# Finer-grained scheduling of the prologue, the operand build, the softmax endings and the norm bounds

A Trainium2 kernel in raw Bass for eight cores, reviewed for correctness before it was run.

## The reference

~~~python
import numpy as np
import jax
import jax.numpy as jnp
def _softmax(x, axis=-1):
    return jax.nn.softmax(x, axis=axis)
def _gelu(x):
    return jax.nn.gelu(x, approximate=True)
def _silu(x):
    return jax.nn.silu(x)
def _sigmoid(x):
    return jax.nn.sigmoid(x)
def _layernorm(x, axis=-1, eps=1e-5):
    m = jnp.mean(x, axis=axis, keepdims=True)
    v = jnp.var(x, axis=axis, keepdims=True)
    return (x - m) / jnp.sqrt(v + eps)
def _scatter_add(tgt, idx, src, axis=0):
    return tgt.at[idx].add(src)
def _segment_sum(src, seg, n):
    return jax.ops.segment_sum(src, seg, n)
kernel_name = 'mk_prb_d1_jaxref_2048_d7b596'
def setup_inputs(seed: int = 0):
    np.random.seed(seed)
    _w = jnp.asarray
    def _L0_attn_setup():
        import jax, jax.numpy as jnp
        import numpy as np
        B, S, D = (2, 2048, 2048)
        N_HEADS, N_KV_HEADS = (16, 4)
        HEAD_DIM = D // N_HEADS
        def _apply_rope(xh, positions):
            Dh = xh.shape[-1]
            half = Dh // 2
            freqs = 1.0 / 10000.0 ** (jnp.arange(half, dtype=jnp.float32) / half)
            angles = positions[:, None].astype(jnp.float32) * freqs[None, :]
            cos, sin = (jnp.cos(angles), jnp.sin(angles))
            xp = xh.reshape(*xh.shape[:-1], half, 2)
            x0, x1 = (xp[..., 0], xp[..., 1])
            r0 = x0 * cos - x1 * sin
            r1 = x0 * sin + x1 * cos
            return jnp.stack([r0, r1], axis=-1).reshape(xh.shape)
        key = jax.random.key(seed)
        ks = jax.random.split(key, 5)
        x = jax.random.normal(ks[0], (B, S, D), dtype=jnp.float32)
        W_q = jax.random.normal(ks[1], (D, D), dtype=jnp.float32) * 0.02
        W_k = jax.random.normal(ks[2], (D, N_KV_HEADS * HEAD_DIM), dtype=jnp.float32) * 0.02
        W_v = jax.random.normal(ks[3], (D, N_KV_HEADS * HEAD_DIM), dtype=jnp.float32) * 0.02
        W_o = jax.random.normal(ks[4], (D, D), dtype=jnp.float32) * 0.02
        return {'x': x, 'W_q': W_q, 'W_k': W_k, 'W_v': W_v, 'W_o': W_o}
    _L0_attn_in = _L0_attn_setup()
    def _L0_ffn_setup():
        import jax, jax.numpy as jnp
        import numpy as np
        HIDDEN = 2048
        INTER = 8192
        B, S = (4, 1024)
        def _qmatmul(x, w_int8, scale):
            y = jnp.einsum('bsh,ho->bso', x, w_int8.astype(x.dtype))
            return y * scale
        key = jax.random.key(seed)
        ks = jax.random.split(key, 7)
        x = jax.random.normal(ks[0], (B, S, HIDDEN), dtype=jnp.float32)
        w_gate = jax.random.randint(ks[1], (HIDDEN, INTER), -128, 128, dtype=jnp.int32).astype(jnp.int8)
        w_up = jax.random.randint(ks[2], (HIDDEN, INTER), -128, 128, dtype=jnp.int32).astype(jnp.int8)
        w_down = jax.random.randint(ks[3], (INTER, HIDDEN), -128, 128, dtype=jnp.int32).astype(jnp.int8)
        s_gate = jax.random.uniform(ks[4], (INTER,), dtype=jnp.float32) * 0.02 + 0.001
        s_up = jax.random.uniform(ks[5], (INTER,), dtype=jnp.float32) * 0.02 + 0.001
        s_down = jax.random.uniform(ks[6], (HIDDEN,), dtype=jnp.float32) * 0.02 + 0.001
        return {'x': x, 'w_gate': w_gate, 'w_up': w_up, 'w_down': w_down, 's_gate': s_gate, 's_up': s_up, 's_down': s_down}
    _L0_ffn_in = _L0_ffn_setup()
    _d = {
        "L0_attn_x": _L0_attn_in["x"],
        "L0_attn_W_q": _L0_attn_in["W_q"],
        "L0_attn_W_k": _L0_attn_in["W_k"],
        "L0_attn_W_v": _L0_attn_in["W_v"],
        "L0_attn_W_o": _L0_attn_in["W_o"],
        "L0_ffn_w_gate": _L0_ffn_in["w_gate"],
        "L0_ffn_w_up": _L0_ffn_in["w_up"],
        "L0_ffn_w_down": _L0_ffn_in["w_down"],
        "L0_ffn_s_gate": _L0_ffn_in["s_gate"],
        "L0_ffn_s_up": _L0_ffn_in["s_up"],
        "L0_ffn_s_down": _L0_ffn_in["s_down"],
    }
    _x0 = _d["L0_attn_x"]
    _d["L0_attn_x"] = jax.random.normal(jax.random.fold_in(jax.random.key(seed), 1), (8, 2048, 2048), dtype=_x0.dtype)
    del _x0
    return _d
def reference(L0_attn_x, L0_attn_W_q, L0_attn_W_k, L0_attn_W_v, L0_attn_W_o, L0_ffn_w_gate, L0_ffn_w_up, L0_ffn_w_down, L0_ffn_s_gate, L0_ffn_s_up, L0_ffn_s_down):
    def _L0_attn_ref(x, W_q, W_k, W_v, W_o):
        import jax, jax.numpy as jnp
        import numpy as np
        B, S, D = (2, 2048, 2048)
        N_HEADS, N_KV_HEADS = (16, 4)
        HEAD_DIM = D // N_HEADS
        def _apply_rope(xh, positions):
            Dh = xh.shape[-1]
            half = Dh // 2
            freqs = 1.0 / 10000.0 ** (jnp.arange(half, dtype=jnp.float32) / half)
            angles = positions[:, None].astype(jnp.float32) * freqs[None, :]
            cos, sin = (jnp.cos(angles), jnp.sin(angles))
            xp = xh.reshape(*xh.shape[:-1], half, 2)
            x0, x1 = (xp[..., 0], xp[..., 1])
            r0 = x0 * cos - x1 * sin
            r1 = x0 * sin + x1 * cos
            return jnp.stack([r0, r1], axis=-1).reshape(xh.shape)
        b, s, d = x.shape
        positions = jnp.arange(s)
        rep = N_HEADS // N_KV_HEADS
        Q = (x @ W_q).reshape(b, s, N_HEADS, HEAD_DIM).transpose(0, 2, 1, 3)
        K = (x @ W_k).reshape(b, s, N_KV_HEADS, HEAD_DIM).transpose(0, 2, 1, 3)
        V = (x @ W_v).reshape(b, s, N_KV_HEADS, HEAD_DIM).transpose(0, 2, 1, 3)
        Qr = _apply_rope(Q, positions)
        K_rep = jnp.tile(K, (1, rep, 1, 1))
        V_rep = jnp.tile(V, (1, rep, 1, 1))
        Kr = _apply_rope(K_rep, positions)
        scores = jnp.einsum('bhqd,bhkd->bhqk', Qr, Kr) / HEAD_DIM ** 0.5
        weights = jax.nn.softmax(scores, axis=-1)
        out = jnp.einsum('bhqk,bhkd->bhqd', weights, V_rep)
        out = out.transpose(0, 2, 1, 3).reshape(b, s, d)
        return out @ W_o
    def _L0_ffn_ref(x, w_gate, w_up, w_down, s_gate, s_up, s_down):
        import jax, jax.numpy as jnp
        import numpy as np
        HIDDEN = 2048
        INTER = 8192
        B, S = (4, 1024)
        def _qmatmul(x, w_int8, scale):
            y = jnp.einsum('bsh,ho->bso', x, w_int8.astype(x.dtype))
            return y * scale
        gate = jax.nn.silu(_qmatmul(x, w_gate, s_gate))
        up = _qmatmul(x, w_up, s_up)
        fuse = gate * up
        return _qmatmul(fuse, w_down, s_down)
    x = L0_attn_x
    xn = _layernorm(x, axis=-1)
    x = x + _L0_attn_ref(xn, L0_attn_W_q, L0_attn_W_k, L0_attn_W_v, L0_attn_W_o) + _L0_ffn_ref(xn, L0_ffn_w_gate, L0_ffn_w_up, L0_ffn_w_down, L0_ffn_s_gate, L0_ffn_s_up, L0_ffn_s_down)
    return x
~~~

## The kernel before

This version passed the check below.

Parts that the change does not touch are left out, as marked.

~~~python
import contextlib
import math
import numpy as np
import concourse.bass as bass
import concourse.mybir as mybir
from concourse.bass_utils import run_bass_kernel_spmd
F32 = mybir.dt.float32
BF16 = mybir.dt.bfloat16
I8 = mybir.dt.int8
AF = mybir.ActivationFunctionType
ALU = mybir.AluOpType
AX = mybir.AxisListType
S = 2048
D = 2048
H = 16
G = 4
DC = 16
HB = 8
NT = 4
TS = 512
IC = 64
NP = 2
RING = 7
WO_RING = 6
CH = 4
UNITS = 96
LEAD = 80
LAST = 87 * 56 - 28
STEPS = 263
NEG_CBOUND = -1.02 / (2.0 * math.sqrt(128.0))
INV_SQRT_HD = 1.0 / math.sqrt(128.0)
W11, W22, WS2, WS5, WS6, WS7, WS1 = range(7)
X11, X22, XP1, XM3, XM4, XP6, XP7 = range(7)
class Sem:
    def __init__(self, h):
        self.h = h
        self.n = 0
def build_program():
    nc = bass.Bass("TRN2", target_bir_lowering=False)
    dt = nc.dram_tensor
    x_nat = dt("x_nat", [S, D], F32, kind="ExternalInput").ap()
    xTd = dt("xT", [D, S], F32, kind="ExternalInput").ap()
    wqd = dt("wq", [H, 128, DC, 128], F32, kind="ExternalInput").ap()
    wkd = dt("wk", [G, 128, DC, 128], F32, kind="ExternalInput").ap()
    wvd = dt("wv", [128, DC, 512], F32, kind="ExternalInput").ap()
    wod = dt("wo", [DC, 128, DC, 128], F32, kind="ExternalInput").ap()
    wgd = dt("wg8", [IC // 2, 128, 6, HB, 128], I8, kind="ExternalInput").ap()
    wud = dt("wu8", [IC // 2, 128, 6, HB, 128], I8, kind="ExternalInput").ap()
    wdd = dt("wd8", [CH * HB, 128, 6, HB, 128], I8, kind="ExternalInput").ap()
    sgd = dt("sg", [128, IC], F32, kind="ExternalInput").ap()
    sud = dt("su", [128, IC], F32, kind="ExternalInput").ap()
    sdd = dt("sd", [128, DC], F32, kind="ExternalInput").ap()
    cosd = dt("cosT", [128, S], F32, kind="ExternalInput").ap()
    sind = dt("sinT", [128, S], F32, kind="ExternalInput").ap()
    idd = dt("ident", [128, 128], F32, kind="ExternalInput").ap()
    outd = dt("outT", [D, S], F32, kind="ExternalOutput").ap()
    xscr = dt("xn_scr", [2, 128, DC, TS], BF16).ap()
    qscr = dt("q_scr", [H, NT, 128, TS], BF16).ap()
    kscr = dt("k_scr", [G, 128, S], BF16).ap()
# ... lines 60 to 63 left out
    def wait(eng, *tokens):
        for tok in tokens:
            if tok is None:
                continue
            sem, val = tok
            if val > 0 and waited[eng].get(id(sem), 0) < val:
                waited[eng][id(sem)] = val
                streams[eng].append(lambda e, h=sem.h, v=val: e.wait_ge(h, v))
    stack = contextlib.ExitStack()
    with stack:
        mksem = lambda name: Sem(stack.enter_context(nc.semaphore(name)))
        done_by = {"t": mksem("s_t"), "v": mksem("s_v"), "s": mksem("s_s"), "g": mksem("s_g")}
        def op(eng, build):
            sem = done_by[eng]
            sem.n += 1
            streams[eng].append(lambda e, b=build, h=sem.h: b(e).then_inc(h, 1))
            return (sem, sem.n)
        def dma(eng, lane, build):
            lane.n += 16
            streams[eng].append(lambda e, b=build, h=lane.h: b(e).then_inc(h, 16))
            return (lane, lane.n)
        def mm(out, lhsT, rhs, start, stop):
            streams["t"].append(lambda t, o=out, l=lhsT, r=rhs, a=start, z=stop: t.matmul(
                o, l, r, start=a, stop=z, skip_group_check=True))
        def mm_last(out, lhsT, rhs, start, stop):
# ... lines 89 to 103 left out
        KB = 1024
# ... lines 105 to 124 left out
        wv_sb = place("wv_sb", [128, DC, 512], BF16, a_r[0] + 48 * KB)
        xn = [place("xn%d" % i, [128, DC, TS], BF16, a_r[1] + 16 * KB * i) for i in range(NT)]
        cos_sb = [place("cos_sb%d" % i, [128, TS], F32, a_kv + 4 * KB * i) for i in range(NT)]
        sin_sb = [place("sin_sb%d" % i, [128, TS], F32, a_kv + 4 * KB * i + 2 * KB) for i in range(NT)]
# ... lines 129 to 175 left out
        ps_s = stack.enter_context(nc.psum_tensor("ps_s", [128, 2, 512], F32))
        ps_av = stack.enter_context(nc.psum_tensor("ps_av", [128, 512], F32))
        ps_m = stack.enter_context(nc.psum_tensor("ps_m", [128, 512], F32))
# ... lines 179 to 274 left out
        x_loaded = [None] * 16
        def load_x(i):
            wait("y", x_free[i % 4])
            x_loaded[i] = dma("y", l_x[i % 4], lambda y, b=i % 4, r=i * 128: y.dma_start(
                x_t[b][:], x_nat[r:r + 128, :]))
        for i in range(4):
            load_x(i)
        cs_loaded = [None] * NT
        def load_cs(t):
# ... lines 284 to 326 left out
        def ln_transpose(i, halves):
            t, sub = i // 4, i % 4
            wait("t", rows_ready[i])
            for half in range(2):
                b = t_turn[0] % 2
                t_turn[0] += 1
                wait("t", t_free[b])
                for k in range(8):
                    done = op("t", lambda t_, bb=b, kk=k, d=half * 8 + k, q=i % 4: t_.transpose(
                        ps_t[bb][:, kk, :], xn_tm[q][:, d * 128:d * 128 + 128], ident[:]))
                eng = halves[half]
                wait(eng, done)
                dst = xn[t][:, half * 8:half * 8 + 8, sub * 128:sub * 128 + 128]
                if eng == "v":
                    t_free[b] = op("v", lambda v, d=dst, bb=b: v.tensor_copy(d, ps_t[bb][:]))
                else:
                    t_free[b] = op("s", lambda s, d=dst, bb=b: s.activation(d, ps_t[bb][:], AF.Copy))
                cols_ready[i][half] = t_free[b]
            rows_free[i % 4] = done
            if i % 4 == 3 and t >= NP:
                for a in range(4):
                    wait("y", *cols_ready[4 * t + a])
                spilled[t - NP] = dma("y", l_spill[t - NP], lambda y: y.dma_start(xscr[t - NP], xn[t][:]))
        spilled = [None, None]
        m_free = [None]
        av_free = [None]
        s_free = [None, None]
        with contextlib.ExitStack() as pro:
            ps_t = [pro.enter_context(nc.psum_tensor("ps_t%d" % i, [128, 8, 128], BF16)) for i in range(2)]
            ps_k = [pro.enter_context(nc.psum_tensor("ps_k%d" % i, [128, 512], F32)) for i in range(2)]
# ... lines 357 to 363 left out
            behind = []
            def norms(left):
                while len(behind) > left:
                    squared, k, dst, within = behind.pop(0)
                    wait("t", squared, m_free[0])
                    summed = mm_last(ps_m[:], within[:], sqb[k][:], True, True)
# ... lines 370 to 372 left out
            def rotated(n, t, dst, biggest, between=()):
# ... lines 374 to 380 left out
                for d in range(DC - 1):
                    mm(bank[:], w[:, d, :], xn[t][:, d, :], d == 0, False)
                done = mm_last(bank[:], w[:, DC - 1, :], xn[t][:, DC - 1, :], False, True)
                norms(1)
                for f in between:
                    f()
# ... lines 387 to 390 left out
                if n < G:
                    wait("s", freed, sq_free[r])
                    squared = op("s", lambda s: s.activation(sqb[r][:], bank[:], AF.Square))
                    behind.append((squared, r, biggest, ones))
                else:
                    k, at_ = (n * NT + t) // 2 % 2, t % 2 * 64
# ... lines 397 to 401 left out
                rp_free[r] = op("g", lambda g: g.tensor_add(kst[r][:], rpa[r][:], rpb[r][:]))
                if n >= G and t % 2:
                    wait("g", squared)
                    both = op("g", lambda g: g.tensor_add(sqb[k][:], sqb[k][:], squ[k][:]))
                    behind.append((both, k, biggest, halves))
                wait("y", rp_free[r])
                st_free[r] = dma("y", l_kst[r], lambda y: y.dma_start(dst, kst[r][:]))
                return done
            def v_rows(t, sub, between=()):
                vb, tc = sub % 2, 4 * t + sub
                wait("t", wv_loaded, s_free[vb])
                for d in range(DC - 1):
                    mm(ps_s[:, vb, :], xn[t][:, d, sub * 128:sub * 128 + 128], wv_sb[:, d, :], d == 0, False)
                done = mm_last(ps_s[:, vb, :], xn[t][:, DC - 1, sub * 128:sub * 128 + 128],
                               wv_sb[:, DC - 1, :], False, True)
                norms(1)
                wait("s", done, vs_free[sub])
                s_free[vb] = op("s", lambda s: s.activation(vst[sub][:], ps_s[:, vb, :], AF.Copy))
                wait("y", s_free[vb])
                vs_free[sub] = dma("y", l_vst[sub], lambda y: y.dma_start(
# ... lines 422 to 424 left out
                return done
            def keys(t, g, between=()):
                done = rotated(g, t, kscr[g][:, t * TS:t * TS + TS], kmaxs[:, g, t:t + 1], between)
                if t == NT - 1:
                    proj.release(g, done)
                return done
            seen = {}
            def look(i):
                def run():
                    seen[i] = ln_stats(i)
                return run
            def rows(i):
                def run():
                    ln_apply(i, ln_scale(i // 2 % 2, i % 2, 1, seen[i]))
                    if 8 <= i < 12:
                        load_x(i + 4)
                return run
            def cols(i):
                return lambda: ln_transpose(i, ("s", "v"))
            for i in range(4):
                stats = ln_stats(i)
                ln_apply(i, ln_scale(i // 2 % 2, i % 2, 1, stats))
                load_x(i + 4)
                if i == 0:
                    load_cs(0)
                if i:
                    ln_transpose(i - 1, ("s", "s") if i < 3 else ("v", "v"))
            ln_transpose(3, ("s", "v"))
            load_cs(1)
            look(4)()
            rows(4)()
            keys(0, 0)
            wait("g", x_loaded[5])
            wv_loaded = dma("g", l_wv, lambda g: g.dma_start(wv_sb[:], wvd))
            keys(0, 1, [cols(4), look(5)])
            keys(0, 2, [rows(5), look(6)])
            keys(0, 3, [cols(5), rows(6), look(7)])
            rows(7)()
            cols(6)()
            cols(7)()
            for dst, src in ((sg_sb, sgd), (su_sb, sud), (sd_sb, sdd)):
                scales = dma("y", l_const, lambda y, d=dst, s=src: y.dma_start(d[:], s))
            groups = [(keys, 1, k) for k in range(4)] + [(v_rows, t, k) for t in (0, 1) for k in range(4)]
            groups += [(what, t, k) for t in (2, 3) for what in (keys, v_rows) for k in range(4)]
            beside = {4: [look(8)], 5: [rows(8), look(9)], 6: [cols(8), rows(9), look(10)],
                      7: [cols(9), rows(10), look(11)], 8: [cols(10), rows(11), look(12)],
                      9: [cols(11), rows(12), look(13)], 10: [rows(13), look(14)], 11: [cols(12), rows(14), look(15)],
                      12: [cols(13), rows(15)], 13: [cols(14)], 14: [cols(15)]}
            for n, (what, t, k) in enumerate(groups):
                v_last = what(t, k, beside.get(n, ()))
                if n < 2:
                    load_x(2 * n + 8)
                    load_x(2 * n + 9)
                if n in (8, 13):
                    load_cs(2 + n // 13)
                if n == 13:
                    wait("g", x_loaded[15])
                    proj.request(RING - 1)
            wait("v", scales)
            op("v", lambda v: v.tensor_scalar_mul(sgh[:], sg_sb[:], 0.5))
            wait("v", (done_by["v"], done_by["v"].n))
            scale_tables = op("v", lambda v: v.tensor_mul(sgu[:], sgh[:], su_sb[:]))
            wait("v", scale_tables)
            wait("s", scales)
            pair_rows = (rows_ready[15], rows_free[3], v_last)
            wait("s", *pair_rows)
            wait("v", *pair_rows)
            X = xop
            xop_ready = []
            sums = [(XP1, xn[0], 0, xn[1], HB, ALU.add), (XM3, xn[1], 0, xn[1], HB, ALU.subtract),
                    (XM4, xn[0], HB, xn[0], 0, ALU.subtract), (XP6, xn[0], 0, xn[1], 0, ALU.add),
                    (XP7, xn[0], HB, xn[1], HB, ALU.add)]
            for h in range(H):
                for t in range(NT):
                    done = rotated(G + h, t, qscr[h, t], qmax2[:, h % G, h // G, t // 2:t // 2 + 1])
                proj.release(G + h, done)
                if h == 0:
                    xop_ready.append(op("s", lambda s: s.activation(X[:, X11], xn[0][:, 0:HB, :], AF.Copy)))
                    xop_ready.append(op("s", lambda s: s.activation(X[:, X22], xn[1][:, HB:DC, :], AF.Copy)))
                if h % 2 and sums:
                    slot, one, d1, two, d2, how = sums.pop(0)
                    xop_ready.append(op("v", lambda v, s=slot, a=one, i=d1, b=two, k=d2, f=how: v.tensor_tensor(
                        X[:, s], a[:, i:i + HB, :], b[:, k:k + HB, :], f)))
                if h == 10:
                    op("s", lambda s: s.activation(spare[:, 1:2], isq_sb[:], AF.Exp))
                if h == 10:
                    w_free[0][:2] = proj.used[13:15]
                    load_operands(0, PLAIN)
                    load_operands(0, CROSS)
                if h == 11:
                    w_free[0][SUM67] = proj.used[15]
                    load_operands(0, SUM67)
                    add_operands(0, CROSS)
                if h == 12:
                    w_free[0][DIFF] = proj.used[16]
                    sum_operands(0, DIFF)
                    add_operands(0, SUM67)
                if h == 14:
                    w_free[1][:2] = proj.used[17:19]
                    load_operands(1, PLAIN)
                    load_operands(1, CROSS)
                init = dma("y", l_init, lambda y, d=h * 128: y.dma_start(outd[d:d + 128, :], xTd[d:d + 128, :]))
            w_free[1][2:] = [proj.used[19]] * 2
            pro_free = [[t_free[0]], [t_free[1]], list(bank_free[0]), list(bank_free[1])]
            av_free[0] = bank_free[2][0]
            def finish_norms():
                norms(0)
                wait("v", m_free[0])
                for t in range(2):
                    for k in (0, 64):
                        last = op("v", lambda v, a=64 * t, t=t, k=k: v.tensor_copy(
                            qmaxs[k:k + 64, :, :, t::2], qmax2[a:a + 64]))
                wait("v", last)
# ... lines 538 to 544 left out
        ps_f = [stack.enter_context(nc.psum_tensor("ps_f%d" % i, [128, 512], F32)) for i in range(4)]
# ... lines 546 to 549 left out
        def take_ost():
            b = ost_turn[0] % 3
            ost_turn[0] += 1
            return b
        def add_to_output(p, dc, b, cols, written):
            wait("g", written, out_last.get((p, dc), init))
            t0 = 2 * p * TS
            out_last[p, dc] = ost_free[b] = dma("g", l_out[b], lambda g: g.dma_start(
                outd[dc * 128:dc * 128 + 128, t0 + cols.start * TS:t0 + cols.stop * TS].rearrange(
                    "q (t s) -> q t s", s=TS), ost[b][:, cols], accum_op=ALU.add))
        th_free = [None] * 4
        roles = [0, 1, 2, 3]
# ... lines 562 to 566 left out
        def ffn(p, x_ready, att_ready, hooks):
# ... lines 568 to 576 left out
            def request_wo(n):
                i = n % WO_RING
                wait("g", wo_used[n - WO_RING] if n >= WO_RING else wo_gates[i // 2])
                wo_loaded.append(dma("g", l_wo[i], lambda g, f=wod[n ^ 1]: g.dma_start(wo_sb[i][:], f)))
            def project(j):
                if (p, j) == (NP - 1, HB - 1):
# ... lines 583 to 588 left out
                for n in (2 * j, 2 * j + 1):
                    dc = n ^ 1
                    b = staged.pop(dc)
                    plain = (p, n) == (NP - 1, DC - 1)
                    if plain:
# ... lines 594 to 597 left out
                    for tile in range(2):
                        bank, free = wo_banks[(2 * n + tile) % 4]
                        wait("t", wo_loaded[n], *free, *att_ready[tile])
                        for k in range(DC):
                            how = (bank, w[:, k, :], att[tile][k // HB][:, k % HB, :], k == 0, k == DC - 1)
                            if k < DC - 1:
                                mm(*how)
                                yield
                        done = mm_last(*how)
                        while later:
                            later.pop(0)()
                        wait("v", done, ost_written[dc, tile])
                        added = op("v", lambda v, b=b, t=tile, k=bank: v.tensor_add(
                            ost[b][:, t, :], ost[b][:, t, :], k))
                        free[:] = [added]
                        if plain:
                            wait("y", added)
                            dma("y", l_final, lambda y, b=b, t=tile: y.dma_start(
                                outd[dc * 128:dc * 128 + 128, (2 * p + t) * TS:(2 * p + t + 1) * TS], ost[b][:, t]))
                        if n == DC - 1 and tile == 0:
                            kv_free[:] = [[done], [done]]
                        if tile == 0:
                            yield
                    wo_used.append(done)
                    if n + 4 < DC:
                        request_wo(n + 4)
                    if not plain:
                        add_to_output(p, dc, b, slice(0, 2), added)
                    if n in hooks:
                        hooks[n](done)
                    yield
                wo_done[0] = done
            def product(u, slot, piece, x, bank, start, stop, needs):
                w = wab[set_of(u)]
                X = fop if units[u][0] == "down" else xop
                wait("t", w_ready[set_of(u)][piece], *needs, *([fop_ready[x]] if X is fop else x_ready[x]))
                for d in range(HB - 1):
                    mm(ps_f[bank][:], w[:, slot, d, :], X[:, x, d, :], start and d == 0, False)
                    yield
                done = mm_last(ps_f[bank][:], w[:, slot, HB - 1, :], X[:, x, HB - 1, :], False, stop)
                due, later[:] = later[:], []
                for f in due:
                    f()
                return done
            def on_u(build):
                wait("v", u_last[0])
                u_last[0] = op("v", build)
                return u_last[0]
            def gate_result(ic, k, src, ready, freed):
                def squash():
                    wait("s", ready, th_free[k])
                    tanh = op("s", lambda s: s.activation(
                        th[k][:], src[:], AF.Tanh, scale=sgh[:, ic:ic + 1]))
                    def close():
                        wait("v", ready, tanh)
                        th_ready[k] = op("v", lambda v: v.scalar_tensor_tensor(
                            th[k][:], th[k][:], 1.0, src[:], ALU.add, ALU.mult))
                        freed(th_ready[k])
                    later.append(close)
                if k in (0, 3):
                    later.append(squash)
                else:
                    squash()
            def up_result(ic, k, src, ready, freed):
                i = ic // 2 % HB
                wait("v", ready, th_ready[k], fop_read[0])
                slot = {0: X11, 1: XP6, 2: XM4, 3: X22}[k]
                th_free[k] = op("v", lambda v: v.scalar_tensor_tensor(
                    fop[:, slot, i, :], src[:], sgu[:, ic:ic + 1], th[k][:], ALU.mult, ALU.mult))
                fop_ready[slot] = th_free[k]
                freed(th_free[k])
                def combine(dst, one, two, how):
                    wait("v", fop_ready[one], fop_ready[two])
                    fop_ready[dst] = op("v", lambda v: v.tensor_tensor(
                        fop[:, dst, i, :], fop[:, one, i, :], fop[:, two, i, :], how))
                if k == 1:
                    combine(XM3, XP6, X22, ALU.subtract)
                if k == 2:
                    combine(XP7, XM4, X22, ALU.add)
                if k == 0:
                    combine(XP1, X11, X22, ALU.add)
                    combine(XP6, XP6, X11, ALU.add)
                    combine(XM4, XM4, X11, ALU.subtract)
            def down_result(j, k, src, ready, freed):
                dc, tile = 2 * (j % HB) + k // 2, k % 2
                def scale():
                    b = staged[dc] = staged[dc] if dc in staged else take_ost()
                    wait("s", ready, ost_free[b])
                    written = op("s", lambda s: s.activation(
                        ost[b][:, tile, :], src[:], AF.Identity, scale=sd_sb[:, dc:dc + 1]))
                    freed(written)
                    if j // HB == CH - 1:
                        ost_written[dc, tile] = written
                    elif tile == 0:
                        del staged[dc]
                        later.append(lambda: add_to_output(p, dc, b, slice(0, 2), written))
                later.append(scale)
            def result(u, k, bank, ready, freed):
                kind, i = units[u]
# ... lines 697 to 714 left out
            def adds(u, k):
                if u < NP * UNITS and not on_vector(u):
                    add_operands(u, k)
            def sums(u, k):
                if u < NP * UNITS and (k == DIFF or on_vector(u)):
                    sum_operands(u, k)
            def loads(u, k):
                if u < NP * UNITS and not (k == SUM67 and on_vector(u)):
                    load_operands(u, k)
            for u in range(p * UNITS, p * UNITS + UNITS):
# ... lines 725 to 729 left out
                wait("s", done, m3_free[0])
                copied = op("s", lambda s, b=A: s.activation(m3[:], ps_f[b][:], AF.Copy))
                yield
                done = yield from product(u, WS2, CROSS, X11, B, True, False, f_free[B])
                wait("v", done, copied)
                m2_read = m3_free[0] = on_u(lambda v, a=B: v.tensor_add(U[:], m3[:], ps_f[a][:]))
# ... lines 736 to 742 left out
                m1_read = on_u(lambda v, c=C: v.tensor_add(U[:], U[:], ps_f[c][:]))
                sums(u + 1, DIFF)
                yield
                done = yield from product(u, WS6, SUM67, XP6, Dk, True, True, f_free[Dk])
# ... lines 747 to 751 left out
                adds(u + 1, SUM67)
                sums(u + 1, SUM67)
                yield
                done = yield from product(u, WS5, SUM5, X22, A, False, True, [copied])
                free[CROSS] = m5_done = done
                loads(u + 2, CROSS)
                to_u(u, 1, A, done)
                sums(u + 1, CROSS)
                yield
                done = yield from product(u, W22, PLAIN, XM4, B, False, True, [m2_read])
                free[PLAIN] = done
                loads(u + 2, PLAIN)
                to_u(u, 2, B, done)
                sums(u + 1, SUM5)
                yield
                done = yield from product(u, WS7, SUM67, XP7, C, True, True, [m1_read])
                free[SUM67] = done
                loads(u + 2, SUM67)
                if kind == "down" and i % HB == HB - 1:
                    fop_read[0] = done
                if last_up:
# ... lines 773 to 775 left out
                yield
                if kind == "down" and i // HB == CH - 1:
                    yield from project(i % HB)
        kv_free = [[], []]
# ... lines 780 to 785 left out
        def attention(p):
# ... lines 787 to 800 left out
            ahead = None
            closing = None
            def weigh():
                j, i, e = ahead
# ... lines 805 to 810 left out
                done = mm_last(ps_av[:], vt[b][:, 2 * i + 1, :], expT[:, k, TS:2 * TS], False, i == 7)
                exp_used[k].append(done)
                kv_free[b] = [done]
                return done
            def evacuate(av_done):
                wait("s", av_done, avs_free[0])
                av_free[0] = op("s", lambda s: s.activation(av_sb[:], ps_av[:], AF.Copy))
                return av_free[0]
            def fold(acc, summed):
                wait("g", summed)
                return op("g", lambda g: g.tensor_add(acc[:, 0:TS], acc[:, 0:TS], acc[:, TS:]))
            def shift(c):
                acc = c["acc"]
                wait("s", c["sum"])
                c["sum"] = op("s", lambda s: s.activation(acc[0:64, TS:], acc[64:128, 0:TS], AF.Copy))
            def split(c):
                acc = c["acc"]
                wait("g", c["sum"])
                f = op("g", lambda g: g.tensor_add(acc[0:64, 0:TS], acc[0:64, 0:TS], acc[0:64, TS:]))
                wait("g", f, hl_free[0])
                f = op("g", lambda g: g.tensor_copy(hl[0:64, :], acc[0:64, 0:TS]))
                wait("g", f)
                c["low"] = acc_free[c["j"] % 2] = op("g", lambda g: g.tensor_sub(
                    lo[0:64, :], acc[0:64, 0:TS], hl[0:64, :]))
            def lower(c):
                wait("s", c["low"], hl_free[0])
                c["parts"] = op("s", lambda s: s.activation(hl[64:128, :], lo[0:64, :], AF.Copy))
            def total(c):
                wait("t", c["parts"], m_free[0])
                hl_free[0] = mm_last(ps_m[:], ones[:], hl[:], True, True)
                invert(c, 0)
            def invert(c, half):
                wait("v", hl_free[0])
                cols = slice(half * 256, half * 256 + 256)
                c["inverse"] = op("v", lambda v: v.reciprocal(ps_m[:, cols], ps_m[:, cols]))
            def normalise(c):
                j = c["j"]
                h, t = j % 8 // 2 * G + j // 8, 2 * p + j % 2
                wait("v", c["av"], c["inverse"], ao_free[j % 2])
                avs_free[0] = m_free[0] = op("v", lambda v: v.tensor_mul(ao[j % 2][:], av_sb[:], ps_m[:]))
                wait("y", avs_free[0])
                ao_free[j % 2] = dma("y", l_ao[j % 2], lambda y: y.dma_start(ascr[t, :, h, :], ao[j % 2][:]))
            ending = {1: shift, 2: split, 3: lower, 4: total, 5: lambda c: invert(c, 1), 6: normalise}
            for j in range(32):
                g, r, t = j // 8, j % 8 // 2, 2 * p + j % 2
                q, b = qr[j % 2], g % 2
                acc, summed = (acc_0, acc_1)[j % 2], None
                for i in range(8):
                    k = (8 * j + i) % 4
                    wait("t", *s_free)
                    wait("t", qr_ready[j % 2], kv_ready[g])
                    mm(ps_s[:, 0, :], kr[b][:, 256 * i:256 * i + 128], q[:], True, True)
                    done = mm_last(ps_s[:, 1, :], kr[b][:, 256 * i + 128:256 * i + 256], q[:], True, True)
                    wait("s", done, *exp_used[k])
                    e = op("s", lambda s, kk=k, gg=g, rr=r, tt=t: s.activation(
                        expT[:, kk, :], ps_s[:], AF.Exp, bias=bias[:, gg, rr, tt:tt + 1], scale=isq_sb[:]))
                    s_free[:] = [e]
                    exp_used[k] = []
                    if i == 7:
                        qr_free[j % 2] = done
                    if i == 0 and j + 1 < 32:
                        load_qr(j + 1)
                    if closing is not None and i in ending:
                        ending[i](closing)
                    if i == 0:
                        first_e = e
                    else:
                        eng = "v" if i < 3 else "g"
                        wait(eng, e, *((first_e, acc_free[j % 2]) if i == 1 else (summed,)))
                        one = expT[:, (k + 3) % 4, :] if i == 1 else acc[:]
                        summed = op(eng, lambda x, d=acc, o=one, kk=k: x.tensor_add(d[:], o, expT[:, kk, :]))
                        exp_used[k].append(summed)
                        if i == 1:
                            exp_used[(k + 3) % 4].append(summed)
                    if i == 7:
                        summed = fold(acc, summed)
                    if ahead is not None:
                        av_done = weigh()
                        if ahead[1] == 7:
                            closing = dict(pending, av=evacuate(av_done))
                    if i == 2 and j % 8 == 0 and g + 1 < G:
                        load_kv(g + 1)
                    ahead = (j, i, e)
                    if i == 7:
                        pending = dict(sum=summed, j=j, acc=acc)
                    yield
            closing = dict(pending, av=evacuate(weigh()))
            yield
            for i in sorted(ending):
                ending[i](closing)
                yield
        last_pool = (done_by["g"], done_by["g"].n)
        spills = [(l, l.n) for l in l_spill]
        stores = [(l, l.n) for l in (*l_kst, *l_vst)] + spills
        last_t = (done_by["t"], done_by["t"].n)
        wait("y", (done_by["v"], done_by["v"].n), *stores)
        x_ready = {slot: xop_ready for slot in range(7)}
        for p in range(NP):
            att_steps = attention(p)
            next(att_steps)
            n_mm = n_step = 0
            att_ready = [[], []]
            hooks = {}
            if p + 1 < NP:
                next_ready = {}
                def load_raw(slot, src):
                    def load(used):
                        wait("y", x_read[0], *spilled)
                        next_ready[slot] = [dma("y", l_xop[slot], lambda y: y.dma_start(xop[:, slot], src))]
                    return load
                def combine(used, dst, one, two, how):
                    wait("v", used, *next_ready[one], *next_ready[two])
                    next_ready[dst] = [op("v", lambda v: v.tensor_tensor(xop[:, dst], xop[:, one], xop[:, two], how))]
                def combined(*whats):
                    def run(used):
                        for what in whats:
                            combine(used, *what)
                    return run
                hooks = {1: load_raw(X22, xscr[1, :, HB:DC]), 2: load_raw(X11, xscr[0, :, 0:HB]),
                         4: load_raw(XM3, xscr[1, :, 0:HB]), 6: load_raw(XM4, xscr[0, :, HB:DC]),
                         11: combined((XP1, X11, X22, ALU.add)),
                         13: combined((XP6, X11, XM3, ALU.add), (XM3, XM3, X22, ALU.subtract)),
                         15: combined((XP7, XM4, X22, ALU.add), (XM4, XM4, X11, ALU.subtract))}
            for _ in ffn(p, x_ready, att_ready, hooks):
                n_mm += 1
                if p == 0 and n_mm == HB:
                    finish_norms()
                    wait("s", last_pool, *stores)
                    wait("v", last_pool, last_t, *spills)
                while n_step < min(STEPS, STEPS * (n_mm - LEAD) // (LAST - LEAD)):
                    next(att_steps)
                    n_step += 1
                if n_step == STEPS and not att_ready[0]:
                    for (bank, free), tok in zip(wo_banks, (s_free[0], s_free[0], av_free[0], m_free[0])):
                        free[:] = [tok]
                    wait("y", *[(done_by[e], done_by[e].n) for e in "tvsg"], *[(l, l.n) for l in l_ao])
                    for tile in range(2):
                        for half in range(2):
                            dma("y", l_att[tile], lambda y, d=att[tile][half],
                                f=ascr[2 * p + tile, :, half * HB:half * HB + HB]: y.dma_start(d[:], f))
                        att_ready[tile].append((l_att[tile], l_att[tile].n))
            if p + 1 < NP:
                x_ready = next_ready
                s_free[:] = [free[0] for bank, free in wo_banks[:2]]
                av_free[0], m_free[0] = wo_banks[2][1][0], wo_banks[3][1][0]
                wait("s", wo_done[0])
                wait("v", wo_done[0])
        for lane in (*l_out, l_final):
            wait("y", (lane, lane.n))
        with nc.Block() as block_:
            @block_.tensor
            def _(t):
                for f in streams["t"]:
                    f(t)
            @block_.vector
            def _(v):
                for f in streams["v"]:
# ... lines 968 to 1013 left out
def kernel(L0_attn_x, L0_attn_W_q, L0_attn_W_k, L0_attn_W_v, L0_attn_W_o,
# ... lines 1015 to 1026 left out
    for c in range(8):
        m = dict(shared)
        m["x_nat"] = np.ascontiguousarray(x[c])
        m["xT"] = np.ascontiguousarray(x[c].T)
        in_maps.append(m)
    res = run_bass_kernel_spmd(nc, in_maps, core_ids=list(range(8)))
    out = np.stack([np.asarray(res.results[c]["outT"]).T for c in range(8)], axis=0)
    return np.ascontiguousarray(out.astype(np.float32))
~~~

## The change

The edit smooths engine load without changing the arithmetic. In the prologue, layer-norm rows 5 to 7 run together ahead of two key projections, and three x loads move earlier. The FFN operand copies and sums are cut into smaller pieces spread over the query heads. In attention, the softmax-denominator reciprocal is done in quarters, with normalisation one step after the last quarter, and the step count grows to match. The last two norm reductions are separated so that the tensor engine does not wait for both in a row.

~~~diff
--- before.py
+++ after.py
@@ -25,9 +25,9 @@
 CH = 4
 UNITS = 96
 LEAD = 80
 LAST = 87 * 56 - 28
-STEPS = 263
+STEPS = 265
 NEG_CBOUND = -1.02 / (2.0 * math.sqrt(128.0))
 INV_SQRT_HD = 1.0 / math.sqrt(128.0)
 W11, W22, WS2, WS5, WS6, WS7, WS1 = range(7)
 X11, X22, XP1, XM3, XM4, XP6, XP7 = range(7)
@@ -455,14 +455,18 @@
             rows(4)()
             keys(0, 0)
             wait("g", x_loaded[5])
             wv_loaded = dma("g", l_wv, lambda g: g.dma_start(wv_sb[:], wvd))
-            keys(0, 1, [cols(4), look(5)])
-            keys(0, 2, [rows(5), look(6)])
-            keys(0, 3, [cols(5), rows(6), look(7)])
-            rows(7)()
-            cols(6)()
-            cols(7)()
+            keys(0, 1, [cols(4)])
+            for i in (5, 6, 7):
+                look(i)()
+                rows(i)()
+            keys(0, 2)
+            keys(0, 3)
+            for i in (5, 6, 7):
+                cols(i)()
+            load_x(8)
+            load_x(9)
             for dst, src in ((sg_sb, sgd), (su_sb, sud), (sd_sb, sdd)):
                 scales = dma("y", l_const, lambda y, d=dst, s=src: y.dma_start(d[:], s))
             groups = [(keys, 1, k) for k in range(4)] + [(v_rows, t, k) for t in (0, 1) for k in range(4)]
             groups += [(what, t, k) for t in (2, 3) for what in (keys, v_rows) for k in range(4)]
@@ -472,10 +476,9 @@
                       12: [cols(13), rows(15)], 13: [cols(14)], 14: [cols(15)]}
             for n, (what, t, k) in enumerate(groups):
                 v_last = what(t, k, beside.get(n, ()))
                 if n < 2:
-                    load_x(2 * n + 8)
-                    load_x(2 * n + 9)
+                    load_x(n + 10)
                 if n in (8, 13):
                     load_cs(2 + n // 13)
                 if n == 13:
                     wait("g", x_loaded[15])
@@ -493,19 +496,23 @@
             xop_ready = []
             sums = [(XP1, xn[0], 0, xn[1], HB, ALU.add), (XM3, xn[1], 0, xn[1], HB, ALU.subtract),
                     (XM4, xn[0], HB, xn[0], 0, ALU.subtract), (XP6, xn[0], 0, xn[1], 0, ALU.add),
                     (XP7, xn[0], HB, xn[1], HB, ALU.add)]
+            copies = [(slot, src, i) for slot, src in ((X11, xn[0][:, 0:HB, :]), (X22, xn[1][:, HB:DC, :]))
+                      for i in range(0, HB, 2)]
+            sums = [(slot, one, d1 + i, two, d2 + i, i, how) for slot, one, d1, two, d2, how in sums for i in (0, HB // 2)]
             for h in range(H):
                 for t in range(NT):
                     done = rotated(G + h, t, qscr[h, t], qmax2[:, h % G, h // G, t // 2:t // 2 + 1])
+                    if copies:
+                        slot, src, i = copies.pop(0)
+                        xop_ready.append(op("s", lambda s, k=slot, f=src, i=i: s.activation(
+                            X[:, k, i:i + 2, :], f[:, i:i + 2, :], AF.Copy)))
                 proj.release(G + h, done)
-                if h == 0:
-                    xop_ready.append(op("s", lambda s: s.activation(X[:, X11], xn[0][:, 0:HB, :], AF.Copy)))
-                    xop_ready.append(op("s", lambda s: s.activation(X[:, X22], xn[1][:, HB:DC, :], AF.Copy)))
-                if h % 2 and sums:
-                    slot, one, d1, two, d2, how = sums.pop(0)
-                    xop_ready.append(op("v", lambda v, s=slot, a=one, i=d1, b=two, k=d2, f=how: v.tensor_tensor(
-                        X[:, s], a[:, i:i + HB, :], b[:, k:k + HB, :], f)))
+                if h and sums:
+                    slot, one, d1, two, d2, i, how = sums.pop(0)
+                    xop_ready.append(op("v", lambda v, s=slot, a=one, j=d1, b=two, k=d2, i=i, f=how: v.tensor_tensor(
+                        X[:, s, i:i + HB // 2, :], a[:, j:j + HB // 2, :], b[:, k:k + HB // 2, :], f)))
                 if h == 10:
                     op("s", lambda s: s.activation(spare[:, 1:2], isq_sb[:], AF.Exp))
                 if h == 10:
                     w_free[0][:2] = proj.used[13:15]
@@ -838,20 +845,21 @@
             def total(c):
                 wait("t", c["parts"], m_free[0])
                 hl_free[0] = mm_last(ps_m[:], ones[:], hl[:], True, True)
                 invert(c, 0)
-            def invert(c, half):
+            def invert(c, quarter):
                 wait("v", hl_free[0])
-                cols = slice(half * 256, half * 256 + 256)
+                cols = slice(quarter * 128, quarter * 128 + 128)
                 c["inverse"] = op("v", lambda v: v.reciprocal(ps_m[:, cols], ps_m[:, cols]))
             def normalise(c):
                 j = c["j"]
                 h, t = j % 8 // 2 * G + j // 8, 2 * p + j % 2
                 wait("v", c["av"], c["inverse"], ao_free[j % 2])
                 avs_free[0] = m_free[0] = op("v", lambda v: v.tensor_mul(ao[j % 2][:], av_sb[:], ps_m[:]))
                 wait("y", avs_free[0])
                 ao_free[j % 2] = dma("y", l_ao[j % 2], lambda y: y.dma_start(ascr[t, :, h, :], ao[j % 2][:]))
-            ending = {1: shift, 2: split, 3: lower, 4: total, 5: lambda c: invert(c, 1), 6: normalise}
+            ending = {1: shift, 2: split, 3: lower, 4: total, 5: lambda c: invert(c, 1), 6: lambda c: invert(c, 2),
+                      7: lambda c: invert(c, 3), 0: normalise}
             for j in range(32):
                 g, r, t = j // 8, j % 8 // 2, 2 * p + j % 2
                 q, b = qr[j % 2], g % 2
                 acc, summed = (acc_0, acc_1)[j % 2], None
@@ -893,12 +901,13 @@
                     ahead = (j, i, e)
                     if i == 7:
                         pending = dict(sum=summed, j=j, acc=acc)
                     yield
+            normalise(closing)
             closing = dict(pending, av=evacuate(weigh()))
             yield
-            for i in sorted(ending):
-                ending[i](closing)
+            for end in ending.values():
+                end(closing)
                 yield
         last_pool = (done_by["g"], done_by["g"].n)
         spills = [(l, l.n) for l in l_spill]
         stores = [(l, l.n) for l in (*l_kst, *l_vst)] + spills
@@ -932,10 +941,12 @@
                          13: combined((XP6, X11, XM3, ALU.add), (XM3, XM3, X22, ALU.subtract)),
                          15: combined((XP7, XM4, X22, ALU.add), (XM4, XM4, X11, ALU.subtract))}
             for _ in ffn(p, x_ready, att_ready, hooks):
                 n_mm += 1
+                if p == 0 and n_mm == 3 * HB:
+                    finish_norms()
                 if p == 0 and n_mm == HB:
-                    finish_norms()
+                    norms(1)
                     wait("s", last_pool, *stores)
                     wait("v", last_pool, last_t, *spills)
                 while n_step < min(STEPS, STEPS * (n_mm - LEAD) // (LAST - LEAD)):
                     next(att_steps)
~~~

## The check

The check is the build for the chip, then a run in the instruction-level simulator with its race detector on. The run must end, and the outputs must be finite and agree with the reference within bounds. The ways it can end:

A. it passes
B. a data race: two accesses to the same memory (SBUF, PSUM or DRAM) that nothing orders, a PSUM bank conflict among them
C. a semaphore race: a wait that different increments can meet, or an increment or clear that is not ordered with a wait and can change what the wait sees
D. deadlock or hang: instructions wait on each other for ever, whether the build finds the cycle, the simulator stops, or the run times out
E. NaN or inf turns up in an output or on the way
F. wrong values: finite, but they differ from the reference by more than the check allows
G. a read of memory that was never written or still holds another tile's data, or an access out of bounds
H. the build refuses the kernel: no space, an operand or instruction that the hardware rules do not allow, or a check of the builder such as low-precision accumulation
I. the chip stops the program with an error

## The review, before the run

**Step count.** The old generator had 256 loop yields, one after the last evacuation and six endings, 263 in all. It was driven by one bare `next(att_steps)` plus 263. That version passed, so exactly one yield must sit in the omitted head of `attention`. The new count is 1 + 256 + 1 + 8 = 266 yields against 1 + 265 calls. The last call therefore runs the final `normalise` before `n_step == STEPS` takes its tokens and the `l_ao` counts.

**Ending order.** At step (j+1, 0) the line `ending[i](closing)` runs before `weigh()` replaces `closing`, so key 0 normalises the older record, j-1.
- `normalise` sets `avs_free[0]`, and the `evacuate` that follows waits for it, so the single `av_sb` is safe.
- At j=0 and at (1,0) `closing` is None.
- Record 30 is normalised by the explicit `normalise(closing)` after the loop.
- Record 31 runs `ending.values()` in insertion order 1..7, 0, which puts `normalise` last. The old `sorted(ending)` would have put it first.

**ps_m in attention.** `total` at i=4 waits for `m_free[0]`, set by the `normalise` at i=0 of the same j. The four reciprocals cover columns 0–127 through 384–511, each after `hl_free[0]`. `normalise` waits for the last one, and the vector semaphore count covers the other three. The tensor engine cannot rewrite the bank in between.

**Operand pieces.** `copies` has 8 entries, used up during heads 0 and 1. `sums` has 10, popped at h=1..10. Each half uses `d1 + i`, `d2 + i` and destination `i:i + 4`, so all of XP1, XM3, XM4, XP6 and XP7 is written. No slot is written before the `pair_rows` waits. The copies start up to three projections earlier, but `keys(1, …)` and `v_rows(1, …)` already ordered ACT behind the `xn[0]` and `xn[1]` writes. All tokens enter `xop_ready`, which `product` waits for. The lambdas bind their loop variables.

**Prologue.**
- `rows(5..7)` write `xn_tm[1..3]`, released by the transposes of rows 1–3.
- The stats-then-apply sequence is the same one used for rows 0–3.
- `load_x(8)` and `load_x(9)` wait for `x_free[0]` and `x_free[1]`, set by rows 4 and 5.
- `load_x(n + 10)` gives 10 and 11, so each of 8..11 is loaded once, before `look(8)` at group 4.
- `cols(5..7)` are still emitted before `keys(1, 0)`.

**Deadlock and semaphores.** Every wait takes a token from an operation already emitted, so emission order is a valid order for all queues. A lane of `l_x` is reused only after its previous load was consumed.

**Least trusted place: the deferred norm.** After head 15, `behind` holds two entries, for t=1 (k=0) and t=3 (k=1). `norms(1)` at `n_mm == 8` handles the first. The second now reads `sqb[1]` and `halves` at `n_mm == 24`, after the `last_t` wait at 8, which does not cover it.

Between those points the code writes `U` twice, and weight pieces. The weight pieces are gated by `proj.used`, so they appear to reuse the projection ring. ACT writes `m3` before step 8 and nothing else visible until product 4. From then on its writes follow a tensor token later than the norm. The danger would be `U` placed over `sqb[1]` or `halves`, and those placements are not shown. The attention preloads were already issued before the norms in the passing version, so they cannot overlap these tiles.

`finish_norms` at 24 still precedes the first attention `Exp`. The pacing expression first reaches 1 at n_mm = 98, since 265·18 // 4764 = 1. `ps_m` is otherwise untouched until later attention steps.

**Numerics.** Splitting columns does not alter any value.

Chances: A 80, B 9, C 1, D 2, E 1, F 3, G 1, H 2, I 1.

Forecast: A

## The result

The version passed the check.

## An earlier try

An earlier version of this change produced NaN or inf:

~~~text
NonfiniteError: a_scr has 65536 nan elements, 12.5%
~~~

From that version to this one:

~~~diff
--- before.py
+++ after.py
@@ -896,18 +896,19 @@
                         av_done = weigh()
                         if ahead[1] == 7:
                             closing = dict(pending, av=evacuate(av_done))
                     if i == 2 and j % 8 == 0 and g + 1 < G:
                         load_kv(g + 1)
                     ahead = (j, i, e)
                     if i == 7:
                         pending = dict(sum=summed, j=j, acc=acc)
                     yield
+            normalise(closing)
             closing = dict(pending, av=evacuate(weigh()))
             yield
             for end in ending.values():
                 end(closing)
                 yield
         last_pool = (done_by["g"], done_by["g"].n)
         spills = [(l, l.n) for l in l_spill]
         stores = [(l, l.n) for l in (*l_kst, *l_vst)] + spills
         last_t = (done_by["t"], done_by["t"].n)
~~~

## Which parts matter

Each of these was run through the same check:

- the change without its part at lines 29 to 29 (from `STEPS = 263`) of the kernel before: produced NaN or inf ("NonfiniteError: a_scr has 65536 nan elements, 12.5%")
- the change without its part at lines 459 to 477 (from `keys(0, 1, [cols(4), look(5)])`) of the kernel before: passed the check

## Why

Two places decide this version, and a run covers each. Both concern whether every softmax record gets its `normalise`, the only function shown that stores a head's output: `y.dma_start(ascr[t, :, h, :], ao[j % 2][:])`.

**The record left over when the loop ends.** `normalise` now has key 0. At step i=0 of head j, `ending[i](closing)` runs before `weigh()` and before `closing = dict(pending, av=evacuate(av_done))`. It therefore finishes record j-2.
- The 32 trips finish records 0 to 29. Trips 0 and 1 find `closing` None.
- Record 31 is closed by `for end in ending.values():`.
- Only `normalise(closing)` after the loop closes record 30.

The earlier try differed by that one line and gave `a_scr has 65536 nan elements, 12.5%`. The numbers fit. For j=30, `h = j % 8 // 2 * G + j // 8` gives 15, with tile 0. One stored block is 128 × 512 = 65536 elements. The load of `half * HB:half * HB + HB` spans eight heads, so one missing head is one eighth.

**The step count.** The old generator shows 256 + 1 + 6 = 263 yields. It was driven by one bare `next(att_steps)` plus 263. Because that version passed, one more yield must sit in the lines left out at the head of `attention`.

The new generator has 1 + 256 + 1 + 8 = 266 yields, and the calls are 1 + 265. With `STEPS = 263` the 264 calls stop after `invert(c, 2)` of record 31. The fourth reciprocal and the `normalise` of record 31 are then never emitted. That record is head 15 of tile 1, again one block of 65536, and the run without this part gave the same message. The message does not name the tile; that comes from the code.

**Buffers held longer.**
- `av_sb` now lives until i=0 of the next head but one. `evacuate` waits for `avs_free[0]`, and `normalise` is emitted before it, so the token is the right one. Were `evacuate` emitted before the older record's `normalise`, the wait would take an older token and `av_sb` could be overwritten before its read (not run).
- `ps_m` is refilled by `total`, which waits for `m_free[0]` from the preceding `normalise`. The four slices `quarter * 128` cover all 512 columns. The wait on `c["inverse"]` takes the vector semaphore's count at the fourth reciprocal, which covers the three before it.
- The tail takes the dictionary's own order, 1 to 7 and then 0. The old `sorted(ending)` would call `normalise` first on a fresh record that has no `"inverse"` yet (not run).

**Operand pieces.** Eight copies and ten half sums cover every slot, and all their tokens join `xop_ready`, which `product` waits for.

**Prologue.** The kernel with the old prologue block also passed. The regrouping of rows, columns and `load_x` is thus neutral for the check. Rows 8 to 11 are each loaded once in both forms.

**Deferred norm.** After head 15 `behind` holds two entries. `norms(1)` pops one at `n_mm == HB` and `finish_norms()` the other at 24. The first loop-driven attention step comes at 98, since 265 · 18 // 4764 is 1. Both norm matmuls come after `last_t` was taken, and the second now also comes after the waits at `n_mm == HB`. Whether anything written from 8 to 24 overlaps `sqb[1]` or `halves` depends on placements left out above. The clean runs, this one and the one with the old prologue block, are evidence there, and no run removed this part alone.

## On a chip

The pass says nothing about speed. The Trainium skill's VectorE page says each Vector instruction with SBUF sources pays a fixed extra latency and advises tiles of at least 512 elements. The half sums still hold 2048 elements per partition, so the split stays within that advice but pays the latency five more times; whether the better overlap pays for that, or for the quartered PSUM reciprocals of 128 columns, rests on nothing shown.

## The review in hindsight

The forecast was right. The step that decided it was counting yields against calls: "1 + 256 + 1 + 8 = 266 yields against 1 + 265 calls", with the one hidden yield derived from the fact that the old version passed. The other was following `closing` record by record to "Record 30 is normalised by the explicit `normalise(closing)` after the loop". The two failing runs remove exactly these two supports.

The review named the deferred norm as the least trusted place and gave B its largest share after A. That was a fair mark, since the placements that would settle it are left out. It did not say what would follow if either support were missing: one unwritten block of 128 × 512 per pass in the attention scratch. The code shown was enough to work that out.

## What to carry to other kernels

When a stage of a software pipeline moves past the end of its trip, list which record each trip finishes and which records are left when the loop ends; each of those needs its own drain. When a generator is driven by a fixed count, recount its yields after every change, because a count that is too small can drop the last stages without an error at build and show up only as never-written memory, which the simulator fills with NaN. Divide the size of a reported NaN region by the size of one store to estimate how many stores are missing from the memory that the message covers; the same store may be missing elsewhere, as here in the second pass.
